# A change to a kernel

A Trainium2 kernel in raw Bass. Each change is traced through the code before it is run; then its result is given, and at the end why.

## The inputs

From the reference program:

~~~python
kernel_name = 'mk_seq_preln_d2_jaxref_r8_4b1d4a'
~~~

The reference program's inputs, by name, type and shape:

~~~text
L0_attn_x: float32 [8, 512, 128]
L0_attn_Qw: float32 [128, 128]
L0_attn_Qb: float32 [128]
L0_attn_Kw: float32 [128, 128]
L0_attn_Kb: float32 [128]
L0_attn_Vw: float32 [128, 128]
L0_attn_Vb: float32 [128]
L0_ffn_Wr: float32 [128, 9]
L0_ffn_Wg: float32 [9, 128, 352]
L0_ffn_Wu: float32 [9, 128, 352]
L0_ffn_Wd: float32 [9, 352, 128]
L1_attn_latent_queries: float32 [1, 64, 16, 8]
L1_attn_W_k: float32 [128, 128]
L1_attn_W_v: float32 [128, 128]
L1_attn_W_g: float32 [1024, 128]
L1_attn_W_p: float32 [128, 128]
L1_ffn_Wg: float32 [128, 8]
L1_ffn_bg: float32 [8]
L1_ffn_W1: float32 [8, 128, 512]
L1_ffn_b1: float32 [8, 512]
L1_ffn_W2: float32 [8, 512, 128]
L1_ffn_b2: float32 [8, 128]
~~~

## The kernel

This version passes the check below. Parts that the changes do not touch are left out, as marked.

~~~python
from contextlib import ExitStack
import concourse.bass as bass
from concourse import mybir
F32 = mybir.dt.float32
BF16 = mybir.dt.bfloat16
I32 = mybir.dt.int32
U32 = mybir.dt.uint32
ALU = mybir.AluOpType
ACT = mybir.ActivationFunctionType
X = mybir.AxisListType.X
P = 128
B, T, C = 8, 512, 128
TILES = B * T // P
Q = T // P
GROUPS = 2
BG = B // GROUPS
TG = BG * Q
EPS = 1e-5
NEG = -1e30
SCALE0 = float(C) ** -0.5
E0, I0, K0 = 9, 352, 2
E1, I1, K1 = 8, 512, 1
HC0, HC1 = -(-I0 // P), I1 // P
CH = 4
# ... lines 25 to 33 left out
KC = 64
# ... lines 35 to 44 left out
NEWTON = 3
LN_STEPS = 3 * NEWTON + 3
# ... lines 47 to 49 left out
def build(nc, a, out):
    ctx = ExitStack()
    with ctx:
# ... lines 53 to 56 left out
        def sem(name):
            return ctx.enter_context(nc.semaphore(name))
# ... lines 59 to 65 left out
        ident_bf, ones_bf, before_bf, causal_bf = (cbf[:, n * P:(n + 1) * P] for n in range(4))
# ... lines 67 to 86 left out
        logits = sb("logits", [P, TILES, E0])
        wr1 = sb("wr1", [P, E1])
        br1 = sb("br1", [P, E1])
        logits1 = sb("logits1", [P, TILES, E1])
# ... lines 91 to 114 left out
        rt_second = sb("rt_second", [P, TG, E0])
        rt_sel = sb("rt_sel", [P, K0, TG, E0])
        rt_selbf = sb("rt_selbf", [P, TG, E0], BF16)
        rt_pos = sb("rt_pos", [P, TG, E0])
        rt_prod = sb("rt_prod", [P, TG, E0])
        rt_max = sb("rt_max", [P, 3, TG])
# ... lines 121 to 124 left out
        rt_end = sb("rt_end", [P, E0])
# ... lines 126 to 128 left out
        rt_posf = sb("rt_posf", [P, K0 * TG])
        rt_int = sb("rt_int", [P, 4, K0 * TG], I32)
        slot = [[sb(f"slot{n}{g}", [P, k, TG], U32) for g in range(GROUPS)] for n, k in ((0, K0), (1, K1))]
        weight = [[sb(f"weight{n}{g}", [P, k, TG]) for g in range(GROUPS)] for n, k in ((0, K0), (1, K1))]
# ... lines 133 to 148 left out
        back = [rows, fetched]
        xs_dram = [nc.dram_tensor(f"xs_dram{g}", (ST * P, C), F32, kind="Internal").ap() for g in range(GROUPS)]
        ys_dram = [nc.dram_tensor(f"ys_dram{g}", (ST * P, C), F32, kind="Internal").ap() for g in range(GROUPS)]
        xs_chunk = [t.rearrange("(c p t) h -> p c (t h)", p=P, t=CH) for t in xs_dram]
        ys_chunk = [t.rearrange("(c p t) h -> p c (t h)", p=P, t=CH) for t in ys_dram]
        bank = [ps(f"bank{n}", [P, 512]) for n in range(8)]
# ... lines 155 to 161 stand in the diff
        const_loaded = sem("const_loaded")
# ... lines 163 to 180 left out
        lg_psum, lg_ready = sem("lg_psum"), sem("lg_ready")
# ... lines 182 to 188 stand in the diff
        ffn0_loaded = sem("ffn0_loaded")
        scattered = [sem(f"scattered{g}") for g in range(GROUPS)]
        fetched_back = [sem(f"fetched_back{g}") for g in range(GROUPS)]
        xs_loaded, xs_psum, xsT_ready = sem("xs_loaded"), sem("xs_psum"), sem("xsT_ready")
# ... lines 193 to 196 left out
        combined = sem("combined")
        att1_loaded, ffn1_loaded = sem("att1_loaded"), sem("ffn1_loaded")
# ... lines 199 to 224 left out
        NT, K_OF = [ST0, ST1], [K0, K1]
# ... lines 226 to 236 left out
        def LnCall(n, last, ahead):
            return n, 0 if ahead else Q, 2 * Q if last else Q
        LN1 = B + 2
        block = ctx.enter_context(nc.Block())
        @block.sync
        def _(sp):
# ... lines 243 to 255 left out
            for dst, name in ((wk1, "wk1"), (wv1, "wv1"), (wg1, "wg1"), (wp1, "wp1"), (lat, "lat"), (wr1, "L1_ffn_Wg")):
                sp.dma_start(dst[:], a[name]).then_inc(att1_loaded, 16)
            sp.dma_start(br1[:, :], a["L1_ffn_bg"].partition_broadcast(P)).then_inc(att1_loaded, 16)
# ... lines 259 to 267 left out
            def load_rows(n, g):
                sp.wait_ge(scattered[g], 16 * (K0 * TG + (K1 * TG if n else 0)))
                c0 = chunk0(n, g)
# ... lines 271 to 295 left out
            sp.wait_ge(out_stored, 16 * GROUPS)
        @block.gpsimd
        def _(pool):
            nc.gpsimd.memset(zeros[:, :], 0.0).then_inc(zeros_ready, 1)
            def scatter(n, g):
                pool.wait_ge(routed, GROUPS * n + g + 1)
                pool.wait_ge(rows_kept, 1 + 16 * (B * n + BG * (g + 1)))
                if n == 0:
                    pool.wait_ge(zero_filled, 16 * GROUPS * (ST // CH))
# ... lines 305 to 310 left out
            def fetch(n, g):
                pool.wait_ge(y_stored, 16 * (chunk0(n, g) + NT[n] // CH))
                if g == 0:
                    for h in range(GROUPS):
                        pool.wait_ge(scattered[h], 16 * (K0 * TG + (K1 * TG if n else 0)))
                for t in range(TG):
                    for k in range(K_OF[n]):
# ... lines 318 to 320 left out
                        ).then_inc(fetched_back[g], 16)
# ... lines 322 to 330 left out
        def _(act):
# ... lines 332 to 336 left out
            def normalise(n, b, dst, first):
                act.wait_ge(ln_step, LN_STEPS * (n + 1))
                for i in range(Q):
                    xt = xb[:, bass.ds(b, 1), i, :].rearrange("p a c -> p (a c)")
# ... lines 341 to 344 left out
            def normalise_next(n, b, m):
                after(act, xnT_psum, 1 + m)
                normalise(n, b, xn, 0).then_inc(xn_ready, 1)
# ... lines 348 to 366 left out
            def evac_x2T(b):
# ... lines 368 to 374 stand in the diff
                if ahead:
                    normalise_next(b + 1, b + 1, b + 1)
                exp_scores(b, 3)
                if ahead:
                    evac_xnT(b + 1)
                if last:
                    normalise_last(b + 1, b - 1, b - 1)
                if ahead:
                    evac_q(b + 1)
                if last:
# ... lines 385 to 390 stand in the diff
                evac_xnT(0)
                evac_q(0)
                evac_k(0)
                sequence0(0, last=False)
# ... lines 395 to 407 stand in the diff
                nc.scalar.activation(gap, gap, ACT.Exp).then_inc(gap_exp, 1)
            def evac_xs(c):
                act.wait_ge(xs_psum, c + 1)
                after(act, up_psum, CH * c)
                nc.scalar.activation(xsT[:, :], bX[:, :], ACT.Copy).then_inc(xsT_ready, 1)
# ... lines 413 to 424 left out
            def experts0(g):
                m0, c0, nch = tile0(0, g), chunk0(0, g), NT[0] // CH
                def chunk(c, first=False, last=False):
                    for t in range(CH):
                        m = c * CH + t
                        silu0(m + m0, t)
                        if t == 3 and not last:
                            evac_xs(c + c0 + 1)
                        if not (first and t < 2):
# ... lines 434 to 445 stand in the diff
                store_y(0, g, nch - 1)
# ... lines 447 to 459 left out
            def evac_xTn(b):
                act.wait_ge(xnT_psum, 1 + B + b + 1)
                nc.scalar.activation(xkT.rearrange("p (n c) -> p n c", n=Q),
                                     bX[:, :].rearrange("p (n c) -> p n c", n=Q)[:, :, 0:KC], ACT.Copy).then_inc(xkT_ready, 1)
                after(act, xT1_ready, 16 * b)
                nc.scalar.activation(xTn[:, :], bX[:, :], ACT.Copy).then_inc(xnT_ready, 1)
            def evac_values(b):
                act.wait_ge(val_psum, b + 1)
                for n in range(2):
                    r = slice(n * KC, (n + 1) * KC)
# ... lines 470 to 476 stand in the diff
                    if s in (9, 11):
                        evac_mixedT(b, s // 2 - 4)
                    if s == 11 and last:
                        evac_x2T(B + b - 1)
                    if last or s >= 2:
                        evac_exT(*unit(b, s - 2))
                    if s == 10 and ahead:
                        evac_values(b + 1)
                    exp_unit(b, s)
                    if s == 7 and ahead:
# ... lines 487 to 504 stand in the diff
                    if s % 2:
                        evac_mixedT(B - 1, 2 + s // 2)
                    if s < 2:
# ... lines 508 to 514 stand in the diff
                nc.scalar.activation(hid[:, t % 2, :], act_out[:, t % 2, :], ACT.Silu).then_inc(hid_ready, 1)
# ... lines 516 to 519 left out
            def experts1(g):
                m0, c0, nch = tile0(1, g), chunk0(1, g), NT[1] // CH
                def chunk(c, first=False, last=False):
                    for t in range(CH):
                        m = c * CH + t
                        silu1(m + m0, t)
                        if not (first and t < 1):
                            evac_hidT1(m + m0 - 1, t - 1)
                        if t == 3 and not last:
                            evac_xs(c + c0 + 1)
                        if t == 2 and not first:
                            store_y(1, g, c - 1)
# ... lines 532 to 537 left out
                store_y(1, g, nch - 1)
            attention0()
            for g in range(GROUPS):
                experts0(g)
# ... lines 542 to 547 stand in the diff
            for n, name in enumerate(("ident", "ones", "before", "causal")):
# ... lines 549 to 552 left out
            def statistics(call, tiles, b):
                n, lo, hi = call
                for j in tiles:
                    if lo <= j < hi:
                        src = quad(b if j < Q else b - 2)
                        ins = nc.vector.bn_stats(bn[:, j, :], src[:, j % Q, :])
                if hi - 1 in tiles:
                    ins.then_inc(ln_stats, 1)
            def aggregate(call, tiles):
                n, lo, hi = call
                if lo in tiles:
                    dve.wait_ge(ln_stats, 2 * n + 1)
                    take_wait()
                for j in tiles:
                    if lo <= j < hi:
                        ins = nc.vector.bn_aggr(mv[:, j, :], bn[:, j, :])
                if hi - 1 in tiles:
                    ins.then_inc(ln_stats, 1)
            def normaliser(call, steps):
                n, lo, hi = call
                r, q, v = root[:, lo:hi], square[:, lo:hi], var[:, lo:hi]
                for k in steps:
# ... lines 575 to 577 left out
                    else:
                        dve.wait_ge(ln_step, LN_STEPS * n + k)
# ... lines 580 to 594 left out
            def normalisers(call, b):
                statistics(call, range(2 * Q), b)
                aggregate(call, range(2 * Q))
                normaliser(call, range(LN_STEPS))
            def rowmax(b, i):
# ... lines 600 to 602 left out
                nc.vector.tensor_scalar(nmx[:, i:i + 1], mx[:, i:i + 1], -SCALE0, None, ALU.mult).then_inc(max_step, 1)
# ... lines 604 to 607 left out
            def add_attn(b, i):
# ... lines 609 to 612 left out
                xt = xb[:, bass.ds(b, 1), i, :].rearrange("p a c -> p (a c)")
                nc.vector.scalar_tensor_tensor(out=xt, in0=bO[i % 2][:, 0:C], scalar=rinv[:, i:i + 1],
                                               in1=xt, op0=ALU.mult, op1=ALU.add).then_inc(attn_added, 1)
            def evac_v(b):
                dve.wait_ge(v_psum, b + 1)
                nc.vector.tensor_tensor(v[:, :].rearrange("p (i c) -> p i c", i=Q),
                                        bQV[:, :].rearrange("p (i c) -> p i c", i=Q),
                                        vb[:, :].unsqueeze(1).to_broadcast([P, Q, C]), ALU.add).then_inc(v_ready, 1)
            def evac_logits0(b):
                dve.wait_ge(lg_psum, 1 + b + 1)
                nc.vector.tensor_copy(logitsb[:, bass.ds(b, 1), :, :].rearrange("p a i e -> p (a i) e"),
                                      bX[:, 0:Q * E0].rearrange("p (i e) -> p i e", i=Q)).then_inc(lg_ready, 1)
            def evac_logits1(b):
                dve.wait_ge(lg_psum, 1 + B + b + 1)
# ... lines 627 to 633 stand in the diff
                    call = LnCall(b + 1, last, ahead)
                    if ahead:
                        dve.wait_ge(x_loaded, 16 * b + 32)
                    if last:
# ... lines 638 to 648 stand in the diff
                if last or ahead:
# ... lines 650 to 664 stand in the diff
                normalisers(call, 0)
                dve.wait_ge(attw_loaded, 16 * 4)
                evac_v(0)
                sequence0(0, last=False)
# ... lines 669 to 687 stand in the diff
                ins.then_inc(route_step, 1)
                dve.wait_ge(route_step, steps[0])
            def first_max(src, sel, top, E):
                ge, cand = rt_ge[:, :, 0:E], rt_cand[:, :, 0:E]
                iota = cst("iota_e")[:, 0:E].unsqueeze(1).to_broadcast([P, TG, E])
                then(nc.vector.tensor_reduce(top, src, X, ALU.max))
                then(nc.vector.tensor_tensor(ge, src, top.unsqueeze(2).to_broadcast([P, TG, E]), ALU.is_ge))
                then(nc.vector.scalar_tensor_tensor(out=cand, in0=ge, scalar=-16.0, in1=iota, op0=ALU.mult, op1=ALU.add))
# ... lines 696 to 712 stand in the diff
                else:
# ... lines 714 to 747 stand in the diff
                w = weight[n][g]
                dve.wait_ge(gap_exp, GROUPS * n + g + 1)
                if n == 0:
                    then(nc.vector.tensor_scalar(rt_den[:, :], rt_gap[:, :, 0], 1.0, None, ALU.add))
                    then(nc.vector.reciprocal(w[:, 0, :], rt_den[:, :]))
                    then(nc.vector.tensor_tensor(w[:, 1, :], rt_gap[:, :, 0], w[:, 0, :], ALU.mult))
                else:
                    then(nc.vector.tensor_reduce(rt_den[:, :], rt_gap[:, :, 0:E1], X, ALU.add))
                    then(nc.vector.reciprocal(w[:, 0, :], rt_den[:, :]))
            def gate0(m, t):
                dve.wait_ge(silu_done, m + 1)
                after(dve, hidT_psum, m - 1)
                nc.vector.tensor_tensor(hid[:, t % 2, 0:I0], act_out[:, t % 2, 0:I0], bU[t % 2][:, 0:I0],
                                        ALU.mult).then_inc(hid_ready, 1)
            def evac_hidT0(m, t):
                dve.wait_ge(hidT_psum, m + 1)
                after(dve, y_psum, m - 1)
# ... lines 765 to 792 stand in the diff
                                        const[:, COLS["cos"][0]:COLS["sin"][1]], ALU.mult).then_inc(key_turned, 1)
                dve.wait_ge(key_turned, b + 1)
                nc.vector.tensor_tensor(kT1[:, :], turned[:, 0, :], turned[:, 1, :], ALU.add).then_inc(kT1_ready, 1)
# ... lines 796 to 813 left out
            def scale_chunks(b, u):
                dve.wait_ge(att_step, 3 * (Q * b + u) + 1)
                nc.vector.tensor_tensor(chunk_out[:, :, :, :], chunk_results(u)[:, :, :, 0:2 * D],
                                        chunk_inv[:, :, :].unsqueeze(3).to_broadcast([P, 2, Q, 2 * D]),
                                        ALU.mult).then_inc(att_step, 1)
# ... lines 819 to 827 left out
            def normalise_gates(b, t):
# ... lines 829 to 833 left out
                nc.vector.tensor_tensor(mixed[:, :, :, :], got[:, :, 0:2 * D].rearrange("p h (k d) -> p h k d", k=2),
                                        gate_inv[:, :, :].unsqueeze(3).to_broadcast([P, HP, 2, D]),
                                        ALU.mult).then_inc(mixed_ready, 1)
            def add_projected(b, t):
# ... lines 838 to 844 stand in the diff
                    if s == 10 and ahead:
# ... lines 846 to 885 left out
                    if s in (9, 11):
# ... lines 887 to 905 stand in the diff
                    if s % 2 == 0:
# ... lines 907 to 909 left out
                call = LnCall(LN1 + B + 1, True, False)
# ... lines 911 to 919 stand in the diff
                nc.vector.tensor_tensor(act_out[:, t % 2, :], bG[t % 2][:, :],
                                        b1[:, bass.ds(e, 1), :].rearrange("p a n -> p (a n)"), ALU.add).then_inc(bias_added, 1)
            def evac_y1(e, m, mg, t):
                dve.wait_ge(y_psum, mg + 1)
                nc.vector.tensor_tensor(ysb[:, bass.ds(m, 1), :].rearrange("p a c -> p (a c)"), bY[t % 2][:, 0:C],
                                        b2[:, bass.ds(e, 1), :].rearrange("p a n -> p (a n)"), ALU.add).then_inc(y_ready, 1)
            def experts1(g):
# ... lines 927 to 944 stand in the diff
            nc.vector.memset(vbd[:], 0.0).then_inc(att1_zeroed, 1)
            nc.vector.memset(attbd[:], 0.0).then_inc(att1_zeroed, 1)
            dve.wait_ge(att1_zeroed, 2)
            for n in range(2):
# ... lines 949 to 965 stand in the diff
            pe.wait_ge(attw_loaded, 16 * 4)
            def t1(m):
                pe.wait_ge(xn_ready, m + 1)
                for i in range(Q):
                    ins = nc.tensor.transpose(bX[:, i * P:(i + 1) * P], xn[:, i, :], ident)
                ins.then_inc(xnT_psum, 1)
# ... lines 972 to 1012 left out
            def route_logits(m, router, E):
                pe.wait_ge(x2T_ready, m + 1)
                for i in range(Q):
# ... lines 1016 to 1022 stand in the diff
                scores(b, 2)
# ... lines 1024 to 1029 stand in the diff
                    after(pe, lg_ready, 1 + b - 1)
                    t1(b + 1)
                pt(b, 3)
                pv(b, 2)
                if last:
                    if ahead:
                        pe.wait_ge(xnT_ready, b + 2)
                    else:
                        pe.wait_ge(lg_ready, 1 + b - 1)
                    t2(b - 1)
# ... lines 1040 to 1045 stand in the diff
                if last:
                    route_logits(b - 1, wr, E0)
            def attention0():
# ... lines 1049 to 1051 left out
                project_v(0)
                sequence0(0, last=False)
# ... lines 1054 to 1074 stand in the diff
            def xs_transpose(c):
                pe.wait_ge(xs_loaded, 16 * c + 16)
                after(pe, xsT_ready, c)
# ... lines 1078 to 1080 left out
            def up0(e, mg, t, chunk):
                if t == 0:
                    pe.wait_ge(xsT_ready, chunk + 1)
# ... lines 1084 to 1104 left out
                ins.then_inc(y_psum, 1)
            def experts0(g):
# ... lines 1107 to 1131 stand in the diff
                pe.wait_ge(xkT_ready, b + 1)
                pe.wait_ge(xnT_ready, B + b + 1)
                for n in range(2):
                    ins = nc.tensor.matmul(bX[:, n * Q * KC:(n + 1) * Q * KC], wk1[:, n, :], xkT, start=True, stop=True)
                ins.then_inc(key_psum, 1)
# ... lines 1137 to 1202 left out
                                    ident).then_inc(mixedT_psum, 1)
# ... lines 1204 to 1210 stand in the diff
                        turn_mixed(b - 1, 2 + s // 2)
# ... lines 1212 to 1221 left out
                    if s in (1, 3) and last:
# ... lines 1223 to 1228 stand in the diff
                            pe.wait_ge(lg_ready, 1 + B + b - 1)
                        t1(B + b + 1)
                    if s == 9 and ahead:
                        keys(b + 1)
                    if s == 10 and last:
                        if ahead:
                            pe.wait_ge(val_ready, 2 * b + 4)
                        else:
# ... lines 1237 to 1254 stand in the diff
                    if s % 2:
# ... lines 1256 to 1261 left out
                        project(B - 1, 2 + s // 2)
# ... lines 1263 to 1269 stand in the diff
                after(pe, bias_added, mg - tile0(1, 0) - 1)
# ... lines 1271 to 1286 left out
                ins.then_inc(y_psum, 1)
            def experts1(g):
# ... lines 1289 to 1309 stand in the diff
                turn1(end - 1 + m0, 3)
                down1(e[2], end - 2 + m0, 2)
                down1(e[3], end - 1 + m0, 3)
# ... lines 1313 to 1318 left out
def _consts():
# ... lines 1320 to 1326 left out
    pos = (np.arange(Q)[:, None] * P + np.arange(KC)[None, :]).reshape(-1).astype(np.float32)
# ... lines 1328 to 1377 left out
~~~

## The check

Each version is built for the chip and then run in the instruction-level simulator with its race detector on. The run must end, and the outputs must be finite and agree with the reference within bounds. A version can fail by a data race, a semaphore race, a deadlock, NaN or inf, wrong values, a read of memory that it has not written, or a refusal by the build. The simulator fills memory that was never written with NaN and refuses most reads of bytes that still belong to an earlier tile.

## Change 1, to the kernel above

~~~diff
--- before.py
+++ after.py
@@ -155,7 +155,7 @@
         bX, bQV, bK, bPT = bank[0], bank[1], bank[2], bank[5]
         bO = [bank[6], bank[7]]
         bS = [bank[3], bank[4]]
-        bRank = bank[7]
+        bRank = [[bank[2], bank[0]], [bank[0], bank[0]]]
         bU1, bT1, bO1 = [bank[1], bank[2], bank[3]], [bank[4], bank[5]], [bank[6], bank[7]]
         bG, bU, bHT, bY = [bank[1], bank[2]], [bank[3], bank[4]], bank[5], [bank[6], bank[7]]
         x_loaded = sem("x_loaded")
@@ -182,7 +182,7 @@
         out_stored = sem("out_stored")
         route_step = sem("route_step")
         chosen = sem("chosen")
-        rank_psum = sem("rank_psum")
+        rank_psum, rank_read = sem("rank_psum"), sem("rank_read")
         gap_ready, gap_exp = sem("gap_ready"), sem("gap_exp")
         routed = sem("routed")
         zeros_ready, zero_filled = sem("zeros_ready"), sem("zero_filled")
@@ -368,7 +368,7 @@
                 act.wait_ge(x2T_psum, 1 + b + 1)
                 after(act, lg_psum, 1 + b)
                 nc.scalar.activation(x2T[:, :], bX[:, :], ACT.Copy).then_inc(x2T_ready, 1)
-            def sequence0(b, last=True, ahead=True):
+            def sequence0(b, last=True, ahead=True, route=False):
                 exp_scores(b, 0)
                 exp_scores(b, 1)
                 exp_scores(b, 2)
@@ -385,6 +385,8 @@
                     evac_x2T(b - 1)
                 if ahead:
                     evac_k(b + 1)
+                if route:
+                    route_exp(0, 0)
             def attention0():
                 act.wait_ge(attw_loaded, 16 * 4)
                 normalise_next(0, 0, 0)
@@ -395,13 +397,12 @@
                 with act.Fori(1, BG) as b:
                     sequence0(b)
                 sequence0(BG)
-                route_exp(0, 0)
-                with act.Fori(BG + 1, B - 1) as b:
+                sequence0(BG + 1, route=True)
+                with act.Fori(BG + 2, B - 1) as b:
                     sequence0(b)
                 sequence0(B - 1, ahead=False)
                 normalise_last(B + 1, B - 1, B - 1)
                 evac_x2T(B - 1)
-                route_exp(0, 1)
             def route_exp(n, g):
                 act.wait_ge(gap_ready, GROUPS * n + g + 1)
                 gap = rt_gap[:, :, 0:1] if n == 0 else rt_gap[:, :, 0:E1]
@@ -434,12 +435,16 @@
                             evac_y(m + m0 - 2, m - 2, t)
                         if t == 1 and not first:
                             store_y(0, g, c - 1)
+                        if t == 2 and last and g == GROUPS - 1:
+                            normalise_next(LN1, 0, B)
                 evac_xs(c0)
                 after(act, y_stored, 16 * c0)
                 chunk(0, first=True)
                 with act.Fori(1, nch - 1) as c:
                     chunk(c)
                 chunk(nch - 1, last=True)
+                if g == GROUPS - 1:
+                    evac_xTn(0)
                 for t in (2, 3):
                     m = (nch - 1) * CH + t
                     evac_y(m + m0, m, t)
@@ -470,7 +475,7 @@
                     nc.scalar.activation(vbd[r, :, :, n, 0:2 * D],
                                          bX[r, 0:2 * C].rearrange("p (u h d) -> p u h d", u=2, h=HP),
                                          ACT.Copy).then_inc(val_ready, 1)
-            def attention1_sequence(b, last=True, ahead=True):
+            def attention1_sequence(b, last=True, ahead=True, route=False):
                 for s in range(UNITS):
                     if s in (1, 3) and last:
                         evac_mixedT(b - 1, 2 + s // 2)
@@ -487,18 +492,19 @@
                         normalise_next(LN1 + b + 1, b + 1, B + b + 1)
                     if s == 8 and ahead:
                         evac_xTn(b + 1)
+                    if s == 7 and route:
+                        route_exp(1, 0)
                     if s == 9 and last:
                         normalise_last(LN1 + b + 1, b - 1, B + b - 1)
             def attention1():
-                normalise_next(LN1, 0, B)
-                evac_xTn(0)
                 evac_values(0)
+                route_exp(0, 1)
                 attention1_sequence(0, last=False)
                 with act.Fori(1, BG) as b:
                     attention1_sequence(b)
                 attention1_sequence(BG)
-                route_exp(1, 0)
-                with act.Fori(BG + 1, B - 1) as b:
+                attention1_sequence(BG + 1, route=True)
+                with act.Fori(BG + 2, B - 1) as b:
                     attention1_sequence(b)
                 attention1_sequence(B - 1, ahead=False)
                 for s in range(4):
@@ -508,7 +514,6 @@
                         evac_exT(B - 1, UNITS - 2 + s)
                 normalise_last(LN1 + B + 1, B - 1, 2 * B - 1)
                 evac_x2T(2 * B - 1)
-                route_exp(1, 1)
             def silu1(m, t):
                 act.wait_ge(bias_added, m - tile0(1, 0) + 1)
                 act.wait_ge(hidT_psum, m - 1)
@@ -542,6 +547,7 @@
             attention1()
             for g in range(GROUPS):
                 experts1(g)
+            route_exp(1, 1)
         @block.vector
         def _(dve):
             dve.wait_ge(const_loaded, 16)
@@ -627,7 +633,7 @@
                 nc.vector.tensor_tensor(logits1b[:, bass.ds(b, 1), :, :].rearrange("p a i e -> p (a i) e"),
                                         bX[:, 0:Q * E1].rearrange("p (i e) -> p i e", i=Q),
                                         br1[:, :].unsqueeze(1).to_broadcast([P, Q, E1]), ALU.add).then_inc(lg_ready, 1)
-            def sequence0(b, last=True, ahead=True):
+            def sequence0(b, last=True, ahead=True, route=False):
                 rowmax(b, 0)
                 rowmax(b, 1)
                 if last or ahead:
@@ -638,11 +644,16 @@
                         dve.wait_ge(attn_added, 1 + Q * b)
                     take_wait()
                     statistics(call, range(2 * Q), b + 1)
+                if route:
+                    choose_first(0, 0)
                 copy_pt(b, 0)
                 if last or ahead:
                     aggregate(call, range(2 * Q))
                     normaliser(call, range(2))
                 rowmax(b, 2)
+                if route:
+                    choose_second(0, 0)
+                    announce(0, 0)
                 if last or ahead:
                     normaliser(call, range(2, 5))
                 copy_pt(b, 1)
@@ -650,15 +661,23 @@
                     normaliser(call, range(5, LN_STEPS))
                 rowmax(b, 3)
                 add_attn(b, 0)
+                if route:
+                    place_experts(0, 0)
                 copy_pt(b, 2)
                 add_attn(b, 1)
                 copy_pt(b, 3)
                 add_attn(b, 2)
+                if route:
+                    place_tokens(0, 0)
                 add_attn(b, 3)
                 if ahead:
                     evac_v(b + 1)
                 if last:
                     evac_logits0(b - 1)
+                if route:
+                    place_slots(0, 0)
+                    place_tiles(0, 0)
+                    weigh(0, 0)
             def attention0():
                 call = LnCall(0, False, True)
                 dve.wait_ge(x_loaded, 16)
@@ -669,19 +688,14 @@
                 with dve.Fori(1, BG) as b:
                     sequence0(b)
                 sequence0(BG)
-                choose(0, 0)
-                place(0, 0)
-                weigh(0, 0)
-                with dve.Fori(BG + 1, B - 1) as b:
+                sequence0(BG + 1, route=True)
+                with dve.Fori(BG + 2, B - 1) as b:
                     sequence0(b)
                 sequence0(B - 1, ahead=False)
                 call = LnCall(B + 1, True, False)
                 dve.wait_ge(attn_added, 1 + Q * B)
                 normalisers(call, B + 1)
                 evac_logits0(B - 1)
-                choose(0, 1)
-                place(0, 1)
-                weigh(0, 1)
             steps = [0]
             def then(ins):
                 steps[0] += 1
@@ -696,17 +710,20 @@
                 then(nc.vector.tensor_reduce(rt_max[:, 2, :], cand, X, ALU.min))
                 then(nc.vector.tensor_tensor(sel, cand, rt_max[:, 2, :].unsqueeze(2).to_broadcast([P, TG, E]),
                                              ALU.is_equal))
-            def choose(n, g):
-                E = (E0, E1)[n]
-                lg = (logits if n == 0 else logits1)[:, TG * g:TG * (g + 1), :]
+            def logits_of(n, g):
+                return (logits, logits1)[n][:, TG * g:TG * (g + 1), :]
+            def choose_first(n, g):
                 dve.wait_ge(lg_ready, 1 + B * n + BG * (g + 1))
+                first_max(logits_of(n, g), rt_sel[:, 0, :, 0:(E0, E1)[n]], rt_max[:, 0, :], (E0, E1)[n])
+            def choose_second(n, g):
+                if n == 0:
+                    then(nc.vector.scalar_tensor_tensor(out=rt_second[:, :, :], in0=rt_sel[:, 0], scalar=NEG,
+                                                        in1=logits_of(n, g), op0=ALU.mult, op1=ALU.add))
+                    first_max(rt_second[:, :, :], rt_sel[:, 1], rt_max[:, 1, :], E0)
+            def announce(n, g):
+                E, lg = (E0, E1)[n], logits_of(n, g)
                 sel = rt_sel[:, :, :, 0:E]
-                first_max(lg, sel[:, 0], rt_max[:, 0, :], E)
                 if n == 0:
-                    second = rt_second[:, :, :]
-                    then(nc.vector.scalar_tensor_tensor(out=second, in0=sel[:, 0], scalar=NEG, in1=lg,
-                                                        op0=ALU.mult, op1=ALU.add))
-                    first_max(second, sel[:, 1], rt_max[:, 1, :], E)
                     nc.vector.tensor_tensor(rt_gap[:, :, 0], rt_max[:, 1, :], rt_max[:, 0, :],
                                             ALU.subtract).then_inc(gap_ready, 1)
                     nc.vector.tensor_tensor(rt_selbf[:, :, 0:E], sel[:, 0], sel[:, 1], ALU.add).then_inc(chosen, 1)
@@ -714,34 +731,40 @@
                     nc.vector.tensor_tensor(rt_gap[:, :, 0:E], lg, rt_max[:, 0, :].unsqueeze(2).to_broadcast([P, TG, E]),
                                             ALU.subtract).then_inc(gap_ready, 1)
                     nc.vector.tensor_copy(rt_selbf[:, :, 0:E], sel[:, 0]).then_inc(chosen, 1)
-            def place(n, g):
-                E, K, N = (E0, E1)[n], K_OF[n], NT[n]
-                sel = rt_sel[:, :, :, 0:E]
+            def place_experts(n, g):
+                E = (E0, E1)[n]
                 tiles, base, end = rt_tiles[:, 0:E], rt_base[:, 0:E], rt_end[:, 0:E]
                 dve.wait_ge(rank_psum, GROUPS * n + g + 1)
-                rank = bRank[:, 0:TG * E].rearrange("p (t e) -> p t e", e=E)
-                then(nc.vector.tensor_scalar(tiles, bRank[:, TG * E:(TG + 1) * E], P - 1.0, None, ALU.add))
+                counts = bRank[n][g][:, 0:(TG + 1) * E].rearrange("p (t e) -> p t e", e=E)
+                then(nc.vector.tensor_scalar(tiles, counts[:, TG, :], P - 1.0, None, ALU.add))
                 then(nc.vector.tensor_scalar(tiles, tiles, 7, None, ALU.logical_shift_right))
                 then(nc.vector.tensor_tensor(rt_below[:, 0:E, 0:E], below[:, 0:E, 0:E],
                                              tiles.unsqueeze(1).to_broadcast([P, E, E]), ALU.mult))
                 then(nc.vector.tensor_reduce(base, rt_below[:, 0:E, 0:E], X, ALU.add))
                 nc.vector.tensor_tensor(end, base, tiles, ALU.add)
-                then(nc.vector.scalar_tensor_tensor(out=rt_pos[:, :, 0:E], in0=base.unsqueeze(1).to_broadcast([P, TG, E]),
-                                                    scalar=float(P), in1=rank, op0=ALU.mult, op1=ALU.add))
-                pos, hi, mid, lo = (rt_int[:, m, 0:K * TG] for m in range(4))
+                nc.vector.scalar_tensor_tensor(out=rt_pos[:, :, 0:E], in0=base.unsqueeze(1).to_broadcast([P, TG, E]),
+                                               scalar=float(P), in1=counts[:, 0:TG, :], op0=ALU.mult,
+                                               op1=ALU.add).then_inc(rank_read, 1)
+                dve.wait_ge(rank_read, GROUPS * n + g + 1)
+            def place_tokens(n, g):
+                E, K = (E0, E1)[n], K_OF[n]
                 for k in range(K):
-                    then(nc.vector.tensor_tensor(rt_prod[:, :, 0:E], sel[:, k], rt_pos[:, :, 0:E], ALU.mult))
+                    then(nc.vector.tensor_tensor(rt_prod[:, :, 0:E], rt_sel[:, k, :, 0:E], rt_pos[:, :, 0:E], ALU.mult))
                     then(nc.vector.tensor_reduce(rt_posf[:, k * TG:(k + 1) * TG], rt_prod[:, :, 0:E], X, ALU.add))
-                then(nc.vector.tensor_copy(pos, rt_posf[:, 0:K * TG]))
+            def place_slots(n, g):
+                pos, hi, mid, lo = (rt_int[:, m, 0:K_OF[n] * TG] for m in range(4))
+                then(nc.vector.tensor_copy(pos, rt_posf[:, 0:K_OF[n] * TG]))
                 nc.vector.tensor_scalar(hi, pos, ~(CH * P - 1) & 0x7FFFFFFF, None, ALU.bitwise_and)
                 nc.vector.tensor_scalar(mid, pos, P - 1, 2, ALU.bitwise_and, ALU.logical_shift_left)
                 then(nc.vector.tensor_scalar(lo, pos, 7, CH - 1, ALU.logical_shift_right, ALU.bitwise_and))
                 then(nc.vector.tensor_tensor(hi, hi, mid, ALU.bitwise_or))
                 then(nc.vector.tensor_tensor(slot[n][g][:, :, :].rearrange("p k t -> p (k t)").bitcast(I32), hi, lo,
                                              ALU.bitwise_or))
+            def place_tiles(n, g):
+                E, N = (E0, E1)[n], NT[n]
                 past = rt_past[:, 0:N, 0:E]
                 then(nc.vector.tensor_tensor(past, cst("iota_j")[:, 0:N].unsqueeze(2).to_broadcast([P, N, E]),
-                                             end.unsqueeze(1).to_broadcast([P, N, E]), ALU.is_ge))
+                                             rt_end[:, 0:E].unsqueeze(1).to_broadcast([P, N, E]), ALU.is_ge))
                 then(nc.vector.tensor_reduce(rt_tile_e[:, 0:N], past, X, ALU.add))
                 nc.vector.tensor_scalar(tile_e[n][g][:, 0:N], rt_tile_e[:, 0:N], E - 1.0, None, ALU.min).then_inc(routed, 1)
             def weigh(n, g):
@@ -765,28 +788,57 @@
                 nc.vector.tensor_copy(hidT[:, t % 2, 0:HC0 * P], bHT[:, 0:HC0 * P]).then_inc(hidT_ready, 1)
             def experts0(g):
                 m0, nch = tile0(0, g), NT[0] // CH
-                def chunk(c, first=False):
+                def chunk(c, first=False, route=False, join=False, last=False):
                     for t in range(CH):
                         m = c * CH + t + m0
+                        if first and g == 0:
+                            if t == 0:
+                                choose_first(0, 1)
+                            if t == 1:
+                                choose_second(0, 1)
+                            if t == 2:
+                                announce(0, 1)
                         gate0(m, t)
                         if not (first and t < 1):
                             evac_hidT0(m - 1, t - 1)
+                        if route:
+                            (place_experts, place_tokens, place_slots, place_tiles)[t](0, 1)
+                        if join:
+                            combine(0, 0, t // 2, range(TG // 2 * (t % 2), TG // 2 * (t % 2 + 1)))
+                        if last:
+                            call = LnCall(LN1, False, True)
+                            if t == 0:
+                                statistics(call, range(Q), 0)
+                            if t == 1:
+                                aggregate(call, range(Q))
+                                normaliser(call, range(LN_STEPS // 2))
+                            if t == 2:
+                                normaliser(call, range(LN_STEPS // 2, LN_STEPS))
                 chunk(0, first=True)
-                with dve.Fori(1, nch) as c:
-                    chunk(c)
+                if g == 0:
+                    chunk(1, route=True)
+                    with dve.Fori(2, nch) as c:
+                        chunk(c)
+                else:
+                    with dve.Fori(1, nch - 2) as c:
+                        chunk(c)
+                    chunk(nch - 2, join=True)
+                    chunk(nch - 1, last=True)
                 evac_hidT0(nch * CH - 1 + m0, 3)
-            def combine(n, g):
-                dve.wait_ge(fetched_back[g], 16 * (K0 * TG + (K1 * TG if n else 0)))
-                for k in range(K_OF[n]):
-                    for t in range(TG):
-                        xt = x[:, TG * g + t, :]
-                        ins = nc.vector.scalar_tensor_tensor(out=xt, in0=back[g][:, k * TG + t, :],
-                                                             scalar=weight[n][g][:, k, t:t + 1], in1=xt,
-                                                             op0=ALU.mult, op1=ALU.add)
+            def combine(n, g, k, tiles):
+                if k == 0 and 0 in tiles:
+                    dve.wait_ge(fetched_back[g], 16 * (K0 * TG + (K1 * TG if n else 0)))
+                for t in tiles:
+                    xt = x[:, TG * g + t, :]
+                    ins = nc.vector.scalar_tensor_tensor(out=xt, in0=back[g][:, k * TG + t, :],
+                                                         scalar=weight[n][g][:, k, t:t + 1], in1=xt,
+                                                         op0=ALU.mult, op1=ALU.add)
+                if TG - 1 in tiles:
                     if k < K_OF[n] - 1:
                         then(ins)
-                ins.then_inc(combined, 1)
-                dve.wait_ge(combined, GROUPS * n + g + 1)
+                    else:
+                        ins.then_inc(combined, 1)
+                        dve.wait_ge(combined, GROUPS * n + g + 1)
             def turn_keys(b):
                 dve.wait_ge(key_psum, b + 1)
                 nc.vector.tensor_tensor(turned[:, :, :].rearrange("p a k -> p (a k)"), bX[:, :],
@@ -838,7 +890,7 @@
                 dve.wait_ge(proj_psum, 1 + Q * b + t + 1)
                 xt = xb[:, bass.ds(b, 1), t, :].rearrange("p a c -> p (a c)")
                 nc.vector.tensor_tensor(xt, xt, bO1[1][:, 0:C], ALU.add).then_inc(proj_added, 1)
-            def attention1_sequence(b, last=True, ahead=True):
+            def attention1_sequence(b, last=True, ahead=True, route=False, join=False):
                 call = LnCall(LN1 + b + 1, last, ahead)
                 norm = last or ahead
                 for s in range(UNITS):
@@ -887,19 +939,34 @@
                         add_projected(b, s // 2 - 4)
                     if s == 11 and last:
                         evac_logits1(b - 1)
+                    if route and s == 0:
+                        choose_first(1, 0)
+                    if route and s == 1:
+                        announce(1, 0)
+                    if route and s == 7:
+                        place_experts(1, 0)
+                    if route and s == 8:
+                        place_tokens(1, 0)
+                    if route and s == 9:
+                        place_slots(1, 0)
+                    if route and s == 10:
+                        place_tiles(1, 0)
+                    if route and s == 11:
+                        weigh(1, 0)
+                    if join and s == 8:
+                        weigh(0, 1)
+                    if join and s == 9:
+                        combine(0, 1, 0, range(TG))
+                    if join and s in (10, 11):
+                        combine(0, 1, 1, range(TG // 2 * (s - 10), TG // 2 * (s - 9)))
             def attention1():
-                call = LnCall(LN1, False, True)
-                normalisers(call, 0)
                 turn_keys(0)
-                attention1_sequence(0, last=False)
-                combine(0, 1)
+                attention1_sequence(0, last=False, join=True)
                 with dve.Fori(1, BG) as b:
                     attention1_sequence(b)
                 attention1_sequence(BG)
-                choose(1, 0)
-                place(1, 0)
-                weigh(1, 0)
-                with dve.Fori(BG + 1, B - 1) as b:
+                attention1_sequence(BG + 1, route=True)
+                with dve.Fori(BG + 2, B - 1) as b:
                     attention1_sequence(b)
                 attention1_sequence(B - 1, ahead=False)
                 for s in range(4):
@@ -911,9 +978,6 @@
                 dve.wait_ge(proj_added, 1 + Q * B)
                 normalisers(call, B + 1)
                 evac_logits1(B - 1)
-                choose(1, 1)
-                place(1, 1)
-                weigh(1, 1)
             def bias1(e, mg, t):
                 dve.wait_ge(up_psum, mg + 1)
                 dve.wait_ge(hid_ready, mg - 1)
@@ -927,18 +991,26 @@
                 m0, nch = tile0(1, g), NT[1] // CH
                 dve.wait_ge(y_stored, 16 * chunk0(1, g))
                 dve.wait_ge(ffn1_loaded, 16 * 4)
-                def chunk(c, first=False, last=False):
+                def chunk(c, first=False, route=False):
                     e = experts_of(mybir.EngineType.DVE, 1, g, c, first)
                     for t in range(CH):
                         m = c * CH + t
+                        if first and g == 0 and t == 0:
+                            choose_first(1, 1)
                         bias1(e[t], m + m0, t)
+                        if first and g == 0 and t == 1:
+                            announce(1, 1)
                         if not (first and t < 2):
                             evac_y1(e[t - 2], m - 2, m + m0 - 2, t)
+                        if route:
+                            (place_experts, place_tokens, place_slots, place_tiles)[t](1, 1)
                     return e
                 chunk(0, first=True)
-                with dve.Fori(1, nch - 1) as c:
+                if g == 0:
+                    chunk(1, route=True)
+                with dve.Fori(2 - g, nch - 1) as c:
                     chunk(c)
-                e = chunk(nch - 1, last=True)
+                e = chunk(nch - 1)
                 for t in (2, 3):
                     m = nch * CH - CH + t
                     evac_y1(e[t], m, m + m0, t)
@@ -949,17 +1021,17 @@
                 nc.vector.memset(vbd[n * KC:(n + 1) * KC, :, :, n, 2 * D:VW], 1.0).then_inc(att1_preset, 1)
                 nc.vector.memset(attbd[n * L:(n + 1) * L, :, 2 * D + n:2 * D + n + 1], 1.0).then_inc(att1_preset, 1)
             attention0()
-            for g in range(GROUPS):
-                experts0(g)
+            experts0(0)
             dve.wait_ge(att1_loaded, 16 * 7)
             nc.vector.tensor_tensor(latbd[:, :, :], lat[:, :].unsqueeze(1).to_broadcast([P, H, L]),
                                     cst("headmask").unsqueeze(2).to_broadcast([P, H, L]), ALU.mult).then_inc(latbd_ready, 1)
-            combine(0, 0)
+            experts0(1)
             attention1()
             for g in range(GROUPS):
                 experts1(g)
-            for g in range(GROUPS):
-                combine(1, g)
+            combine(1, 0, 0, range(TG))
+            weigh(1, 1)
+            combine(1, 1, 0, range(TG))
         @block.tensor
         def _(pe):
             pe.wait_ge(const_cast, 5)
@@ -1016,7 +1088,7 @@
                     ins = nc.tensor.matmul(bX[:, i * E:(i + 1) * E], x2T[:, i * P:(i + 1) * P], router[:, :],
                                            start=True, stop=True)
                 ins.then_inc(lg_psum, 1)
-            def sequence0(b, last=True, ahead=True):
+            def sequence0(b, last=True, ahead=True, route=False):
                 scores(b, 0)
                 scores(b, 1)
                 pt(b, 0)
@@ -1024,6 +1096,8 @@
                 pt(b, 1)
                 pv(b, 0)
                 scores(b, 3)
+                if route:
+                    rank(0, 0)
                 pt(b, 2)
                 pv(b, 1)
                 if ahead:
@@ -1040,6 +1114,8 @@
                 if ahead:
                     project_q(b + 1)
                 pv(b, 3)
+                if route:
+                    pe.wait_ge(rank_read, 1)
                 if ahead:
                     project_k(b + 1)
                     project_v(b + 1)
@@ -1054,21 +1130,20 @@
                 with pe.Fori(1, BG) as b:
                     sequence0(b)
                 sequence0(BG)
-                rank(0, 0)
-                with pe.Fori(BG + 1, B - 1) as b:
+                sequence0(BG + 1, route=True)
+                with pe.Fori(BG + 2, B - 1) as b:
                     sequence0(b)
                 sequence0(B - 1, ahead=False)
                 pe.wait_ge(lg_ready, 1 + B - 1)
                 t2(B - 1)
                 route_logits(B - 1, wr, E0)
-                rank(0, 1)
             def rank(n, g):
                 E = (E0, E1)[n]
                 pe.wait_ge(chosen, GROUPS * n + g + 1)
-                nc.tensor.matmul(bRank[:, 0:TG * E], before_bf, rt_selbf[:, :, 0:E], start=True, stop=False,
+                nc.tensor.matmul(bRank[n][g][:, 0:TG * E], before_bf, rt_selbf[:, :, 0:E], start=True, stop=False,
                                  skip_group_check=True)
                 for t in range(TG):
-                    ins = nc.tensor.matmul(bRank[:, (t + 1) * E:(TG + 1) * E], ones_bf,
+                    ins = nc.tensor.matmul(bRank[n][g][:, (t + 1) * E:(TG + 1) * E], ones_bf,
                                            rt_selbf[:, t, 0:E].unsqueeze(1).to_broadcast([P, TG - t, E]),
                                            start=False, stop=(t == TG - 1), skip_group_check=True)
                 ins.then_inc(rank_psum, 1)
@@ -1107,25 +1182,38 @@
                 m0, c0, nch = tile0(0, g), chunk0(0, g), NT[0] // CH
                 pe.wait_ge(ffn0_loaded, 16 * 3)
                 pe.wait_ge(routed, g + 1)
-                def chunk(c, first=False, last=False):
+                def chunk(c, first=False, last=False, route=False):
                     e = experts_of(mybir.EngineType.PE, 0, g, c, first)
                     for t in range(CH):
                         m = c * CH + t
                         up0(e[t], m + m0, t, c + c0)
+                        if t == 3 and route:
+                            pe.wait_ge(rank_read, 2)
                         if t == 3 and not last:
                             xs_transpose(c + c0 + 1)
                         if not (first and t < 1):
                             turn0(m + m0 - 1, t - 1)
                         if not (first and t < 2):
                             down0(e[t - 2], m + m0 - 2, t)
+                        if t == 0 and route:
+                            pe.wait_ge(xsT_ready, c + c0 + 1)
+                            rank(0, 1)
+                        if t == 3 and last and g == GROUPS - 1:
+                            pe.wait_ge(xsT_ready, c + c0 + 1)
+                            t1(B)
                     return e
                 xs_transpose(c0)
                 chunk(0, first=True)
-                with pe.Fori(1, nch - 1) as c:
+                if g == 0:
+                    chunk(1, route=True)
+                with pe.Fori(2 - g, nch - 1) as c:
                     chunk(c)
                 e = chunk(nch - 1, last=True)
                 end = nch * CH
                 turn0(end - 1 + m0, 3)
+                if g == GROUPS - 1:
+                    pe.wait_ge(att1_loaded, 16 * 7)
+                    keys(0)
                 down0(e[2], end - 2 + m0, 2)
                 down0(e[3], end - 1 + m0, 3)
             def keys(b):
@@ -1204,7 +1292,7 @@
             def project(b, t):
                 pe.wait_ge(mixedT_ready, Q * b + t + 1)
                 nc.tensor.matmul(bO1[1][:, 0:C], mixedT[:, :], wp1[:, :], start=True, stop=True).then_inc(proj_psum, 1)
-            def attention1_sequence(b, last=True, ahead=True):
+            def attention1_sequence(b, last=True, ahead=True, route=False):
                 for s in range(UNITS):
                     produce(b, s)
                     if s in (1, 3) and last:
@@ -1223,6 +1311,11 @@
                         project(b - 1, 2 + s // 2)
                     if s in (9, 11):
                         project(b, s // 2 - 4)
+                    if s == 3 and route:
+                        pe.wait_ge(lg_ready, 1 + B + b - 1)
+                        rank(1, 0)
+                    if s == 8 and route:
+                        pe.wait_ge(rank_read, GROUPS + 1)
                     if s == 8 and ahead:
                         pe.wait_ge(val_ready, 2 * b + 2)
                         if last:
@@ -1237,18 +1330,15 @@
                             pe.wait_ge(lg_ready, 1 + B + b - 1)
                         t2(B + b - 1)
             def attention1():
-                pe.wait_ge(att1_loaded, 16 * 7)
                 pe.wait_ge(latbd_ready, 1)
                 pe.wait_ge(att1_preset, 4)
-                t1(B)
-                keys(0)
                 values(0)
                 attention1_sequence(0, last=False)
                 with pe.Fori(1, BG) as b:
                     attention1_sequence(b)
                 attention1_sequence(BG)
-                rank(1, 0)
-                with pe.Fori(BG + 1, B - 1) as b:
+                attention1_sequence(BG + 1, route=True)
+                with pe.Fori(BG + 2, B - 1) as b:
                     attention1_sequence(b)
                 attention1_sequence(B - 1, ahead=False)
                 for s in range(4):
@@ -1263,7 +1353,6 @@
                 pe.wait_ge(lg_ready, 1 + 2 * B - 1)
                 t2(2 * B - 1)
                 route_logits(2 * B - 1, wr1, E1)
-                rank(1, 1)
             def up1(e, mg, t, chunk):
                 if t == 0:
                     pe.wait_ge(xsT_ready, chunk + 1)
@@ -1289,21 +1378,28 @@
                 m0, c0, nch = tile0(1, g), chunk0(1, g), NT[1] // CH
                 pe.wait_ge(ffn1_loaded, 16 * 4)
                 pe.wait_ge(routed, GROUPS + g + 1)
-                def chunk(c, first=False, last=False):
+                def chunk(c, first=False, last=False, route=False):
                     e = experts_of(mybir.EngineType.PE, 1, g, c, first)
                     for t in range(CH):
                         m = c * CH + t
                         up1(e[t], m + m0, t, c + c0)
+                        if t == 3 and route:
+                            pe.wait_ge(rank_read, GROUPS + 2)
                         if t == 3 and not last:
                             xs_transpose(c + c0 + 1)
                         if not (first and t < 1):
                             turn1(m + m0 - 1, t - 1)
                         if not (first and t < 2):
                             down1(e[t - 2], m + m0 - 2, t)
+                        if t == 0 and route:
+                            pe.wait_ge(xsT_ready, c + c0 + 1)
+                            rank(1, 1)
                     return e
                 xs_transpose(c0)
                 chunk(0, first=True)
-                with pe.Fori(1, nch - 1) as c:
+                if g == 0:
+                    chunk(1, route=True)
+                with pe.Fori(2 - g, nch - 1) as c:
                     chunk(c)
                 e = chunk(nch - 1, last=True)
                 end = nch * CH
~~~

### Trace

**Step 1. The hunks in order.**
- `bRank` goes from bank[7] to a table: (0,0) bank[2], the rest bank[0], which is `bX`.
- `rank_read` is added.
- ACT layer 0: `route_exp(0, 0)` goes into sequence BG+1; `route_exp(0, 1)` leaves `attention0`.
- ACT experts0(1): `normalise_next(LN1, 0, B)` and `evac_xTn(0)` are added.
- ACT layer 1: `route_exp(0, 1)`, `route_exp(1, 0)` and `route_exp(1, 1)` move.
- DVE layer 0: `choose`/`place` are split; the group 0 parts go into sequence BG+1, the group 1 parts into experts0(0) chunks 0 and 1.
- DVE experts0(1): `combine(0, 0, ...)` and the LN1 statistics are added.
- DVE layer 1: `combine(0,1)`, group 0 routing, and group 1 routing in experts1(0) move. `weigh(1, 1)` goes to the end.
- PE: all four `rank` calls move, with waits on `rank_read`; `t1(B)` and `keys(0)` move into experts0(1).

**Step 2. Sizes.** TG = 4·4 = 16. `counts` is 17·9 = 153 fp32, 612 bytes, or 17·8·4 = 544 bytes. Both lie inside one 2 KiB bank. The view `counts[:, TG, :]` names the same columns as the old `TG * E:(TG + 1) * E`.

**Step 3. rank(0,0) in sequence 5, bank[2].** Can PE and DVE wait on each other? PE issues `pv(b, 0)` and `scores(b, 3)`, then waits `chosen` 1. DVE reaches `announce` after `copy_pt(b, 0)` and `rowmax(b, 2)`, both fed by earlier PE work. DVE then needs `add_attn(b, 0)`, fed by `pv(b, 0)`, before `place_experts`, which waits `rank_psum` 1. PE next writes bank[2] in `project_k(b + 1)`, after `pe.wait_ge(rank_read, 1)`. ACT's `route_exp` follows `evac_k(b + 1)`, and DVE's `weigh` comes last. There is no cycle. The waits inside `scores` are left out, so the key evacuation before this write is not visible.

**Step 4. Split helpers.** `rank_read` rises only on DVE: 1, 2, 3, 4. PE waits 1, 2, GROUPS+1 = 3, GROUPS+2 = 4. In `place_experts`, `end` has no increment, but the later `dve.wait_ge(rank_read, ...)` and further `then` waits stand before `place_tiles` reads `rt_end`. VectorE is strict FIFO. All `then` calls stand outside `Fori`, so the Python count remains true.

**Step 5. rt_gap lifetime.** `announce(0,1)` follows `weigh(0,0)`. ACT reads it in `route_exp(0,1)`, and `weigh(0,1)` waits `gap_exp` 2 in attention1 sequence 0, before `announce(1,0)` in sequence 5. `weigh(1,0)` at s = 11 precedes `announce(1,1)`. The last use waits 4, supplied after `experts1`. These uses are ordered.

**Step 6. combine(0,0) in chunk nch-2.** t = 0: k 0, tiles 0 to 7, with the `fetched_back` wait. t = 1: tiles 8 to 15, `then`. t = 2 and 3 do k 1, ending in `combined` 1 and its wait. The last chunk then runs `statistics`, with tile 3 in `range(Q)`, so `ln_stats` rises. `normaliser` takes 0 to 5, then 6 to 11. ACT's `normalise_next` at t = 2 follows `silu0` of that tile, so DVE's `gate0` can proceed. PE's `t1(B)` waits `xn_ready` 9, and `keys(0)` waits for both evacuations. No cycle appears in the printed lines.

**Step 7. rank(0,1) into bX.** In chunk 1, t = 0, PE waits `xsT_ready` c+c0+1 = 2, so chunk 1's transposes have been copied out. `rank_read` 2 guards `xs_transpose(2)` at t = 3. This place is guarded on both sides.

**Step 8. Which waits left with the removed `rank(0, 1)`?** PE's old `attention0` ended:
`route_logits(B - 1, wr, E0)` then `rank(0, 1)`.
That call began with `pe.wait_ge(chosen, 2)`. DVE raised `chosen` to 2 only after `evac_logits0(B - 1)`, which reads `bX[:, 0:Q * E0]`, 36 columns. So the old wait also ordered that read before every later PE write of bank[0].

In the new code PE goes from `route_logits(B - 1, ...)` straight to `experts0(0)`: `ffn0_loaded` 48, `routed` 1, then `xs_transpose(0)`. That helper prints `pe.wait_ge(xs_loaded, 16 * c + 16)` = 16 and `after(pe, xsT_ready, c)` with c = 0. Its result goes to `bX`, since `evac_xs` copies `bX[:, :]`.

**Step 9. Does some other wait carry the order?**
- `routed` 1 comes from `place_tiles(0, 0)` in DVE's sequence 5, before `evac_logits0(7)`.
- `xs_loaded` 16 comes from `load_rows(0, 0)`, which waits `scattered[0]` = 16·32 = 512. `scatter(0, 0)` waits `routed` 1 and `rows_kept` 1+16·4 = 65, both met before the tail of `attention0`.
- `ffn0_loaded` is a load of weights.
- `xsT_ready` at c = 0 asks nothing new.
- The last `lg_ready` wait on PE is `1 + B - 1` = 8, before `t2(B - 1)`; it covers logits of sequence 6. `evac_logits0(7)` raises it to 9, and no printed PE line waits for 9 here.
- ACT's `evac_x2T(B - 1)` precedes the logits matmul and says nothing about DVE's read.

Lines 1078 to 1080 are left out; the three lines stand where the transposes and their `xs_psum` increment must be. Lines 271 to 295 of the sync queue are also unseen.

**Step 10. What the machine does.** `lg_psum` reaches 1+8 = 9 and DVE begins copying bank[0]. PE may already have group 0's rows loaded, since group 0 was routed two sequences earlier, and starts the transposes into bank[0]. The Trainium skill's PSUM page says that a TensorE write and a VectorE access to one bank × quadrant at once raise `PSUM_COLLISION`, and that nothing arbitrates. The same bytes are overwritten as well.

**Step 11. Layer 1.** The tail is the same: `route_logits(2 * B - 1, wr1, E1)` is followed by `experts1(0)`, where `routed` 3 was raised in sequence 5. `rank(1, 1)`, which waited `chosen` 4, is gone. `evac_logits1(7)` is again unordered with `xs_transpose(c0)`. This is a second instance, met later.

**Step 12. Weighing.** The moved routing holds up in the printed lines; the removed block took with it the only visible wait between DVE's last logits read and PE's next write to bank[0]. DVE itself reaches `choose_first(0, 1)` only afterwards, so there should be no hang, and the first fault should be the unordered write after read on bank[0] at the start of `experts0(0)`. The remaining doubt lies in the omitted lines.

Verdict before the run: it fails with a data race (chance of passing: 12 in 100).

### Result

The version failed with a data race.

~~~text
PsumBankConflict: PSUM bank conflict (core 0): DVE READ(bank0) and the earlier PE WRITE(bank0) both use PSUM bank 0, partitions 0-31, and nothing orders them: the earlier instruction is PE instruction #389 and engine DVE is only synchronized with PE instructions through #385.
Prior Instruction I-6227 :  PE Matmult out=[dt.float32@bank0_set+384:[[512, 128], [1, 128]]] in=[dt.float32@const_set:[[1243, 128], [1, 128]], dt.float32@xs_set+384:[[512, 128], [1, 128]]] start_tensor_calc=True stop_tensor_calc=True is_transpose=True tile_size=(128, 128) tile_position=(0, 0)  update:S[xs_psum]++1
Current Instruction I-3300 : DVE TensorCopy wait:S[lg_psum]>=9 out=[dt.float32@logits_set+252:[[288, 128], [1, 36]]] in=[dt.float32@bank0_set:[[512, 128], [1, 36]]]  update:S[lg_ready]++1
~~~

## Trying a fix

Step 8 found this: I-3300 is `evac_logits0(7)`, waiting `lg_psum` 9, and I-6227 is the `xs` transpose raising `xs_psum`, both on bank 0. PE must wait for `lg_ready` 1 + B = 9 after the final logits; step 11's twin needs 1 + 2·B = 17.

~~~diff
--- before.py
+++ after.py
@@ -1138,4 +1138,5 @@
                 t2(B - 1)
                 route_logits(B - 1, wr, E0)
+                pe.wait_ge(lg_ready, 1 + B)
             def rank(n, g):
                 E = (E0, E1)[n]
@@ -1354,4 +1355,5 @@
                 t2(2 * B - 1)
                 route_logits(2 * B - 1, wr1, E1)
+                pe.wait_ge(lg_ready, 1 + 2 * B)
             def up1(e, mg, t, chunk):
                 if t == 0:
~~~

Each wait asks for the increment carried by DVE's last logits read of that layer, so no later PE write to `bX` can overtake it. DVE's two evacuations need only earlier PE work, including the `lg_psum` increment just before the wait, so no cycle arises. The counts 9 and 17 follow the printed pattern. The main risk is a second fault hidden by the first, in the moved `keys(0)`, the early combine or left-out buffer sharing; the printed lines show none. Chance of passing: 80 in 100.

The patched version passed the check.

The pass confirms that the wait for `lg_ready` 9 orders the reported pair; the patched version was not run on a chip. It cures the fault: only PE's start on `bX` before the last logits copy is given up, and the moved routing stays. The forecast's "need only earlier PE work" is too narrow, since the logits matmuls also wait on ACT's `x2T_ready`. No run tested the wait for 17 alone, so that hunk is not proven.

## Why change 1 failed

The rule that decides is one bank and quadrant, not one address: the message names bank 0, partitions 0-31, and the PSUM page of the Trainium skill gives the same rule. Before change 1, the `chosen` wait at the head of `rank(0, 1)` kept PE behind the copy.

A chip would be harmed too if the accesses overlap: the page gives `PSUM_COLLISION` without arbitration and wrong read data.

The trace in hindsight. Steps 8 and 9 decided it, and both hold.

Step 10's "The same bytes are overwritten as well" is likely but is not the reported pair, which is columns 384 and up against 0 to 35.

The result settles the doubt about lines 1078 to 1080 and the sync queue: nothing there orders the read. Step 11's second instance was never reported by a run; the patched version closes it with a wait for `lg_ready` 17. Step 3 left the key evacuation inside `scores` unseen; the pass raises no objection there, in the simulator only.

To carry over. When a call that begins with a semaphore wait is moved or removed on an engine's queue, list what that wait also ordered. Check that this engine's next access to the same PSUM bank and quadrant is still ordered, directly or through other waits, after the other engine's last access to it, even when the columns differ.
